# Attention block: layer norms, QKV and output projections, head-wise softmax, residual additions

A Trainium2 kernel in raw Bass, and a series of changes to it. Each change is traced through the code, then its result is given.

The tokens are cut into `NT` = 128 tiles of 128 rows, handled as `NV` = 64 pairs, and the tiles are normalised, projected by PE to keys, queries and values, mixed, projected again and passed through further layer norms. PE writes PSUM, ACT and DVE read the results out, Pool does element-wise work and reciprocal roots, and SP and ACT issue the DMAs. Before the steady loop `for p in range(2, NV - 1)` a start phase prepares the weights: `spread` copies row 0 of a weight into a PSUM bank, `even_out` subtracts it, `squares` and `totals` sum the squares, and `scale` turns each total into a power of two. In that phase the PSUM banks `ps_v`, `ps_y`, `ps_o` and `ps_s` serve several short-lived purposes each. Only semaphore waits order the engines; `spare` adds nops on PE.

## The inputs

The reference program's inputs, by name, type and shape:

~~~text
L0_attn_x: float32 [8, 2048, 512]
L0_attn_Wq: float32 [512, 512]
L0_attn_bq: float32 [512]
L0_attn_Wk: float32 [512, 512]
L0_attn_bk: float32 [512]
L0_attn_Wv: float32 [512, 512]
L0_attn_bv: float32 [512]
L0_attn_Wo: float32 [512, 512]
L0_attn_bo: float32 [512]
L0_ffn_attn_mask: bool [2048, 2048]
L0_ffn_Wg: float32 [512, 16]
L0_ffn_Wq: float32 [16, 512, 64]
L0_ffn_bq: float32 [16, 64]
L0_ffn_Wkv: float32 [16, 512, 128]
L0_ffn_bkv: float32 [16, 128]
L0_ffn_Wo: float32 [16, 64, 512]
L0_ffn_bo: float32 [512]
L0_ffn_ln_g: float32 [512]
L0_ffn_ln_b: float32 [512]
~~~

## The kernel

This version passes the check below. Parts that the changes do not touch are left out, as marked.

~~~python
from contextlib import ExitStack
import concourse.bass as bass
from concourse import mybir
F32 = mybir.dt.float32
F32R = mybir.dt.float32r
F16 = mybir.dt.float16
I32 = mybir.dt.int32
ALU = mybir.AluOpType
ACT = mybir.ActivationFunctionType
AX = mybir.AxisListType
P = 128
B, S, E = 8, 2048, 512
H = 16
D = E // H
EC = E // P
NT = B * S // P
NV = NT // 2
EPS = 1e-5
SCALE = 1.0 / float(D) ** 0.5
XS = 64.0
DMA = 16
def fused(nc, xa, xt, xr, wq, wk, wv, wo, w_row, bo, ln_g, ln_b, v_d, x_d, out):
    with ExitStack() as ctx:
        def sb(name, shape, dt=F32):
            return ctx.enter_context(nc.sbuf_tensor(name, shape, dt))
        def sem(name):
            return ctx.enter_context(nc.semaphore(name))
        def bank(name):
            return ctx.enter_context(nc.psum_tensor(name, [P, E], F32))
# ... lines 30 to 88 left out
        ps_s = ctx.enter_context(nc.psum_tensor("ps_s", [P, 2, E], F32))
        ps_o = ctx.enter_context(nc.psum_tensor("ps_o", [P, 2, E], F32))
# ... lines 91 to 94 left out
        w0_spread = sem("w0_spread")
        w_even = sem("w_even")
        b_put = sem("b_put")
        w_squared = sem("w_squared")
        w_total = sem("w_total")
        w_power = sem("w_power")
        w_scaled = sem("w_scaled")
        qk_done = sem("qk_done")
# ... lines 103 to 130 left out
        dev_put = sem("dev_put")
        xhi_done = sem("xhi_done")
        xlo_done = sem("xlo_done")
        k_ready = sem("k_ready")
# ... lines 135 to 175 left out
        raw = {"k": x1[:, 0:2, :, :].rearrange("p a b e -> p (a b) e"), "q": res[:, :, :, :].rearrange("p a b e -> p (a b) e"),
               "v": o_sb[:, :, :, :].rearrange("p a b e -> p (a b) e")}
        raw["o"] = raw["k"]
        w_0 = {"k": z[0:1, 0, 0, :], "q": z[0:1, 1, 0, :], "v": x1[0:1, 2, 0, :]}
        w0_bank = {"k": ps_v[:, :], "q": ps_q[:, :], "v": ps_s[:, 0, :]}
        xT_bank = [ps_y[:, :], ps_s[:, 1, :]]
        w_b = {"k": z[0:1, 0, 1, :], "q": z[0:1, 1, 1, :], "v": x1[0:1, 2, 1, :]}
        order = "kqvo"
        def scale_of(k):
            n = order.index(k)
            return w_scale[:, n:n + 1].bitcast(F32)
        def back_of(k):
            n = order.index(k)
            return w_back[:, n:n + 1].bitcast(F32)
        halved = {("k", 0): 1, ("k", 1): 2, ("q", 1): 3, ("v", 1): 4, ("o", 0): 5, ("o", 1): 6}
        halved_too = {("q", 0): 1, ("v", 0): 2}
        squared = {("k", "w"): 1, ("k", "b"): 2, ("q", "w"): 3, ("q", "b"): 4, ("k", 0): 5, ("k", 1): 6, ("q", 1): 7, ("q", 0): 8,
                   ("v", "w"): 9, ("v", "b"): 10, ("v", 1): 11, ("v", 0): 12, ("o", 1): 13, ("o", 0): 14}
        row_junk = {"k": (v_tok[0][0:1, :], v_tok[1][0:1, :]), "q": (q_sb[0:1, :], oT_hi[0][0:1, :, :].rearrange("p a n -> p (a n)")),
                    "v": (v_key[0][0:1, :, :].rearrange("p r d -> p (r d)"), v_key[1][0:1, :, :].rearrange("p r d -> p (r d)"))}
        taken = {"k": (0, 1), "q": (1, 0), "v": (1, 0), "o": (0, 1)}
        def nth(k, i):
            return 2 * order.index(k) + taken[k].index(i) + 1
        def total_of(k):
            n = order.index(k)
            return {"k": ps_o[:, 1, :], "q": ps_v[:, :], "v": ps_o[:, 1, :], "o": ps_y[:, :]}[k][:, n:n + 1]
        END = NT - 4
        end_z_of = [x_t[0][:, 0, :, :].rearrange("p e n -> p (e n)"), x_t[0][:, 1, :, :].rearrange("p e n -> p (e n)"),
                    x_in[0][:, 0, :], x_in[0][:, 1, :]]
        end_o_of = [o_sb[:, 0, 0, :], o_sb[:, 0, 1, :], x_in[1][:, 0, :], x_in[1][:, 1, :]]
        y_bank = {END: ps_k[:, :], END + 1: ps_q[:, :], END + 3: ps_v[:, :]}
        end_by = {END: "ADA", END + 1: "AAA", END + 2: "AAD", END + 3: "ADD"}
        def turns(t, k):
            return end_by[t][:"ABC".index(k) + 1].count("A")
        def leans(t, k):
            return (end_by[t][0] == "D") + (k == "C" and end_by[t][2] == "D")
        def late(v):
            return v >= NV - 4
        def x1_of(t):
            return x1[:, t // 2 % 3, t % 2, :]
        halves = (slice(0, 2), slice(2, 4))
        k_bank, q_bank, v_bank = {1: ps_o[:, 0, :]}, {1: ps_o[:, 1, :]}, {1: ps_y[:, :]}
        def half_of(t):
            return slice(E // 2 * (t % 2), E // 2 * (t % 2) + E // 2)
        def both(t):
            return (t | 1) + 1
        def mixed_in(t):
            return ps_s[:, :, half_of(0)] if t == NT - 1 else ps_o[:, :, half_of(t)]
        def o_turned(t):
            return (xT_hi[0], xT_lo[0], xT_16[0]) if t == END + 1 else (oT_hi[t % 2], oT_lo[t % 2], oT_16[t % 2])
        def mixed_by(t):
            return NT - 1 if t == NT - 2 else both(t)
        def pair(v):
            return 0 <= v < NV
        block = ctx.enter_context(nc.Block())
        @block.sync
        def _(sp):
            def load_x(v):
                sp.dma_start(x_in[v % 2][:, :, :], xa[v]).then_inc(x_loaded[v % 2], DMA)
            def load_xt(v):
                sp.dma_start(x_t[v % 2][:, :, :, :], xt[v]).then_inc(xt_loaded[v % 2], DMA)
            def load_r(v):
                sp.dma_start(res[:, v % 2, :, :], xr[v]).then_inc(r_loaded[v % 2], DMA)
            def load_half(k, w, i):
                sp.dma_start(raw[k][:, halves[i], :], w[:, halves[i], :]).then_inc(w_loaded[k][i], DMA)
            def rows_store(v):
                sp.wait_ge(root_done["X"], v + 1)
                if v >= 3:
                    sp.wait_ge(mr_loaded[v % 2], DMA * ((v - 1) // 2))
                sp.dma_start(x_d[v % 2], mr[v % 3][:, :, :].rearrange("p k j -> p (k j)")).then_inc(mr_stored[v % 2], DMA)
# ... lines 246 to 252 left out
            def rows_of(v):
                rows_store(v)
                rows_load(v)
            def keys_out(t):
                sp.wait_ge(kT_done, t + 1)
                if t >= 2:
                    sp.wait_ge(s_ready, t - 1)
                else:
                    sp.wait_ge(k_zeroed, 1)
                for g in range(4):
# ... lines 263 to 265 left out
            def probs_half_out(t):
                sp.wait_ge(pT_done, t + 1)
                if t >= 2:
                    sp.wait_ge(o_ready, t - 1)
                else:
                    sp.wait_ge(p_zeroed, 1)
                for c in range(2, 4):
# ... lines 273 to 275 left out
            def end_store(t):
                sp.wait_ge(end_out[t - END], 1)
                sp.dma_start(out[t // 2][:, t % 2, :], end_o_of[t - END]).then_inc(stored[t // 2 % 2], DMA)
            def values_back(t):
                sp.wait_ge(v_stored[t % 2], DMA * (t // 2 + 1))
                if t >= 2:
                    sp.wait_ge(o_ready, t - 1)
                sp.dma_start(v_key[t % 2][:, :, :],
                             v_d[t % 2].rearrange("(r w) (h d) -> (w h) r d", w=8, d=D)).then_inc(v_moved[t % 2], DMA)
            def next_x(v):
                sp.wait_ge(stats_done["X"], 2 * (v - 1))
                load_x(v)
            def next_xt(v):
                if v == 2:
                    sp.wait_ge(rows_ready, 2)
                else:
                    sp.wait_ge(xlo_done, 2 * v - 4)
                load_xt(v)
            def store(v):
                sp.wait_ge(out_done, 2 * (v + 1))
                sp.dma_start(out[v], o_sb[:, v % 2, :, :]).then_inc(stored[v % 2], DMA)
# ... lines 297 to 385 left out
        def _(pool):
            def root(k, v, scale=1.0, eps=EPS):
                pool.wait_ge(aggr_done[k], 2 * (v + 1))
                nc.gpsimd.tensor_scalar(ve[k][:, :], mv[k][:, :, 1], scale, eps, ALU.mult, ALU.add).then_inc(var_done[k], 1)
                pool.wait_ge(var_done[k], v + 1)
                nc.gpsimd.tensor_tensor(rs[k][:, v % 2, :], ve[k][:, :], minus_half[:, :], ALU.pow).then_inc(root_done[k], 1)
            def x_root(v):
                pool.wait_ge(aggr_done["X"], 2 * (v + 1))
                nc.gpsimd.tensor_scalar(ve["X"][:, :], mr[v % 3][:, 1, :], 1.0 / XS ** 2, EPS / XS ** 2, ALU.mult, ALU.add).then_inc(var_done["X"], 1)
                pool.wait_ge(var_done["X"], v + 1)
                nc.gpsimd.tensor_tensor(mr[v % 3][:, 1, :], ve["X"][:, :], minus_half[:, :], ALU.pow).then_inc(root_done["X"], 1)
# ... lines 397 to 403 left out
            def x_norm(t):
                v, j = t // 2, t % 2
                pool.wait_ge(levelled, t - 1)
                nc.gpsimd.tensor_tensor(x_t[v % 2][:, j, :, :], x_t[v % 2][:, j, :, :],
                                        mr_row[v % 2][:, :, 1, j].unsqueeze(1).to_broadcast([P, EC, P]), ALU.mult
                                        ).then_inc(centred, 1)
            def x_low(t):
                pool.wait_ge(xhi_done, 2 * (t + 1))
                nc.gpsimd.tensor_tensor(xT_lo[t % 2][:, :, :], x_t[t // 2 % 2][:, t % 2, :, :],
                                        xT_hi[t % 2][:, :, :].bitcast(F32), ALU.subtract).then_inc(xlo_done, 1)
            def half(k, i, w_16):
                pool.wait_ge(w_scaled, 2 * order.index(k) + 1)
                if k != "o":
                    pool.wait_ge(w_even, nth(k, i))
                    if i == 0:
                        pool.wait_ge(b_put, order.index(k) + 1)
                nc.gpsimd.tensor_scalar(w_16[:, halves[i], :], raw[k][:, halves[i], :], scale_of(k), 1.0, ALU.mult, ALU.mult
                                        ).then_inc(w_half, 1)
            def put_bias(k):
                pool.wait_ge(row_loaded[k], DMA)
                pool.wait_ge(w_even, nth(k, 0))
                nc.gpsimd.tensor_copy(raw[k][0:1, 0, :], w_b[k]).then_inc(b_put, 1)
            def x1_add(v, j):
                pool.wait_ge(lny_done, 2 * v + j + 1)
                nc.gpsimd.tensor_tensor(x1[:, v % 3, j, :], x1[:, v % 3, j, :], res[:, v % 2, j, :], ALU.add).then_inc(x1_done, 1)
            def z_add(v, j):
                if late(v):
                    pool.wait_ge(z_done, 2 * v + j)
                pool.wait_ge(zg_done, 2 * v + j + 1)
                nc.gpsimd.tensor_tensor(z[:, v % 2, j, :], z[:, v % 2, j, :], b_row[:, :], ALU.add).then_inc(z_done, 1)
            def out_add(v, j):
                if late(v):
                    pool.wait_ge(out_done, 2 * v + j)
                pool.wait_ge(lnz_done, 2 * v + j + 1)
                nc.gpsimd.tensor_tensor(o_sb[:, v % 2, j, :], o_sb[:, v % 2, j, :], x1[:, v % 3, j, :], ALU.add).then_inc(out_done, 1)
            def z_scale(v, j):
                pool.wait_ge(zg_done, 2 * v + j)
                pool.wait_ge(lnx_done, 2 * v + j + 1)
                nc.gpsimd.tensor_tensor(z[:, v % 2, j, :], z[:, v % 2, j, :], g_row[:, :], ALU.mult).then_inc(zg_done, 1)
            def end_root_of(k, t, scale=1.0, eps=EPS):
                i, n = t - END, "ABC".index(k) + 1
                pool.wait_ge(end_aggr[i], n)
                nc.gpsimd.tensor_scalar(end_ve[k][:, i:i + 1], end_mv[k][:, i, 1:2], scale, eps, ALU.mult, ALU.add).then_inc(end_var[i], 1)
                pool.wait_ge(end_var[i], n)
                nc.gpsimd.tensor_tensor(end_rs[k][:, i:i + 1], end_ve[k][:, i:i + 1], minus_half[:, 0:1], ALU.pow).then_inc(end_root[i], 1)
            def end_x_add(t):
                v, i = t // 2, t - END
                pool.wait_ge(end_scaled[i], turns(t, "A"))
                pool.wait_ge(r_loaded[v % 2], DMA * (v // 2 + 1))
                nc.gpsimd.tensor_tensor(x1_of(t), x1_of(t), res[:, v % 2, t % 2, :], ALU.add).then_inc(end_x[i], 1)
            def end_z_scale(t):
                i = t - END
                pool.wait_ge(end_scaled[i], turns(t, "B"))
                nc.gpsimd.tensor_tensor(end_z_of[i], end_z_of[i], g_row[:, :], ALU.mult).then_inc(end_g[i], 1)
            def end_z_add(t):
                i = t - END
                pool.wait_ge(end_g[i], 1)
                nc.gpsimd.tensor_tensor(end_z_of[i], end_z_of[i], b_row[:, :], ALU.add).then_inc(end_z[i], 1)
            def end_out_add(t):
                i = t - END
                pool.wait_ge(end_scaled[i], turns(t, "C"))
                nc.gpsimd.tensor_tensor(end_o_of[i], end_o_of[i], x1_of(t), ALU.add).then_inc(end_out[i], 1)
            def normalise(t):
                pool.wait_ge(inv_done, t + 1)
                nc.gpsimd.tensor_tensor(probs[t % 2][:, :, :, :].rearrange("p i u k -> p (i u) k"),
                                        probs[t % 2][:, :, :, :].rearrange("p i u k -> p (i u) k"),
                                        inv[t % 2][:, :, :].rearrange("p i u -> p (i u)").unsqueeze(2).to_broadcast([P, 32, H]),
                                        ALU.mult).then_inc(norm_done, 1)
# ... lines 472 to 593 left out
        def _(dve):
# ... lines 595 to 605 left out
                for j in range(2):
                    if v == 0:
                        dve.wait_ge(x_first, DMA)
                    nc.vector.bn_stats(st["X"][:, j, :], x_in[v % 2][:, j, :]).then_inc(stats_done["X"], 1)
            def x_aggr(v):
                dve.wait_ge(stats_done["X"], 2 * (v + 1))
                if v >= 4:
                    dve.wait_ge(mr_stored[(v + 1) % 2], DMA * ((v - 2) // 2))
                for j in range(2):
                    nc.vector.bn_aggr(mr[v % 3][:, 0:2, j], st["X"][:, j, :]).then_inc(aggr_done["X"], 1)
            def x_moments(v):
                x_sums(v)
                x_aggr(v)
            def first_norm(j):
                dve.wait_ge(root_done["X"], 1)
                nc.vector.tensor_scalar(x_t[0][:, j, :, :].rearrange("p e n -> p (e n)"), x_in[0][:, j, :], mr[0][:, 0, j:j + 1],
                                        mr[0][:, 1, j:j + 1], ALU.subtract, ALU.mult).then_inc(first_centred, 1)
            def first_lows(j):
                dve.wait_ge(xhi_done, 2 * j + 2)
                nc.vector.tensor_tensor(xT_lo[j][:, :, :], xT_bank[j].rearrange("p (e n) -> p e n", e=EC),
                                        xT_hi[j][:, :, :].bitcast(F32), ALU.subtract).then_inc(first_low, 1)
            def scale(k):
                n = order.index(k)
                dve.wait_ge(w_total, n + 1)
                nc.vector.tensor_scalar(w_exp[:, n:n + 1], total_of(k).bitcast(I32), 24, None, ALU.logical_shift_right
                                        ).then_inc(w_power, 1)
                dve.wait_ge(w_power, n + 1)
                nc.vector.tensor_scalar(w_scale[:, n:n + 1], w_exp[:, n:n + 1], -float(2 ** 23), 200.0 * 2 ** 23, ALU.mult, ALU.add
                                        ).then_inc(w_scaled, 1)
                nc.vector.tensor_scalar(w_back[:, n:n + 1], w_exp[:, n:n + 1], float(2 ** 23), 54.0 * 2 ** 23, ALU.mult, ALU.add
                                        ).then_inc(w_scaled, 1)
            def product_scale(to, a, b, c, done):
                dve.wait_ge(w_scaled, 2 * (order.index(b) + 1))
                nc.vector.scalar_tensor_tensor(to[:, :], back_of(a), c, back_of(b), ALU.mult, ALU.mult).then_inc(done, 1)
            def even_out(k, i):
                dve.wait_ge(w0_spread, order.index(k) + 1)
                dve.wait_ge(w_loaded[k][i], DMA)
                dve.wait_ge(w_squared, squared[k, i])
                part = raw[k][:, halves[i], :]
                nc.vector.tensor_tensor(part, part, w0_bank[k].unsqueeze(1).to_broadcast([P, 2, E]), ALU.subtract).then_inc(w_even, 1)
            def low(k, i, hi, lo):
                dve.wait_ge(w_cast, nth(k, i))
                nc.vector.scalar_tensor_tensor(lo[:, halves[i], :], raw[k][:, halves[i], :], scale_of(k),
                                               hi[:, halves[i], :].bitcast(F32), ALU.mult, ALU.subtract).then_inc(w_split, 1)
            def k_turn(t):
                dve.wait_ge(k_ready, t + 1)
# ... lines 652 to 655 left out
            def q_turn(t):
                dve.wait_ge(q_put, t + 1)
                if t >= 2:
                    dve.wait_ge(s_ready, t - 1)
                nc.vector.transpose(qT[t % 2][:, :, :].rearrange("p n h -> p h n"),
                                    q_sb[:, :].rearrange("p (h d) -> p h d", d=D)).then_inc(qT_done, 1)
            def y_in(t):
                v = t // 2
# ... lines 664 to 667 left out
                if v >= 3:
                    dve.wait_ge(out_done, 2 * (v - 3) + t % 2 + 1)
                nc.vector.scalar_tensor_tensor(x1_of(t), y_bank.get(t, ps_y[:, :]), y_back[:, 0:1], bo_row[:, :], ALU.mult, ALU.add
                                               ).then_inc(y_done, 1)
            def y_stats(t):
# ... lines 673 to 723 left out
            def z_scale(v):
                for j in range(2):
                    dve.wait_ge(lnx_done, 2 * v + j + 1)
                    nc.vector.tensor_tensor(z[:, v % 2, j, :], z[:, v % 2, j, :], g_row[:, :], ALU.mult).then_inc(zg_done, 1)
            def end_sums(k, t):
                i, n = t - END, "ABC".index(k)
                if k == "A":
                    dve.wait_ge(y_done, t + 1)
                else:
                    dve.wait_ge(end_x[i] if k == "B" else end_z[i], 1)
                nc.vector.bn_stats(end_st[k][:, i, :], end_z_of[i] if k == "C" else x1_of(t)).then_inc(end_stats[i], 1)
            def end_moments(k, t):
                i, n = t - END, "ABC".index(k)
                dve.wait_ge(end_stats[i], n + 1)
                nc.vector.bn_aggr(end_mv[k][:, i, :], end_st[k][:, i, :]).then_inc(end_aggr[i], 1)
            def z_scale_one(v, j):
                dve.wait_ge(lnx_done, 2 * v + j + 1)
                dve.wait_ge(zg_done, 2 * v + j)
                nc.vector.tensor_tensor(z[:, v % 2, j, :], z[:, v % 2, j, :], g_row[:, :], ALU.mult).then_inc(zg_done, 1)
            def z_add(v, j):
                dve.wait_ge(zg_done, 2 * v + j + 1)
                dve.wait_ge(z_done, 2 * v + j)
                nc.vector.tensor_tensor(z[:, v % 2, j, :], z[:, v % 2, j, :], b_row[:, :], ALU.add).then_inc(z_done, 1)
            def out_add(v, j):
                dve.wait_ge(lnz_done, 2 * v + j + 1)
                dve.wait_ge(out_done, 2 * v + j)
                nc.vector.tensor_tensor(o_sb[:, v % 2, j, :], o_sb[:, v % 2, j, :], x1[:, v % 3, j, :], ALU.add).then_inc(out_done, 1)
            def end_x_lean(t):
                i = t - END
                dve.wait_ge(end_aggr[i], 1)
                nc.vector.tensor_scalar(x1_of(t), x1_of(t), end_mv["A"][:, i, 0:1], None, ALU.subtract).then_inc(end_lean[i], 1)
# ... lines 755 to 761 left out
            def end_x_add(t):
                v, i = t // 2, t - END
                dve.wait_ge(end_scaled[i], turns(t, "A"))
                dve.wait_ge(r_loaded[v % 2], DMA * (v // 2 + 1))
                nc.vector.tensor_tensor(x1_of(t), x1_of(t), res[:, v % 2, t % 2, :], ALU.add).then_inc(end_x[i], 1)
            def end_z_scale(t):
                i = t - END
                dve.wait_ge(end_scaled[i], turns(t, "B"))
                nc.vector.tensor_tensor(end_z_of[i], end_z_of[i], g_row[:, :], ALU.mult).then_inc(end_g[i], 1)
            def end_z_add(t):
                i = t - END
                dve.wait_ge(end_g[i], 1)
                nc.vector.tensor_tensor(end_z_of[i], end_z_of[i], b_row[:, :], ALU.add).then_inc(end_z[i], 1)
            def end_z_lean(t):
                i = t - END
                dve.wait_ge(end_aggr[i], 2)
                nc.vector.scalar_tensor_tensor(end_z_of[i], x1_of(t), end_mv["B"][:, i, 0:1], g_row[:, :],
                                               ALU.subtract, ALU.mult).then_inc(end_g[i], 1)
# ... lines 780 to 785 left out
            def end_o_lean(t):
                i = t - END
                dve.wait_ge(end_aggr[i], 3)
                nc.vector.tensor_scalar(end_z_of[i], end_z_of[i], end_mv["C"][:, i, 0:1], None, ALU.subtract).then_inc(end_lean[i], 1)
# ... lines 790 to 797 left out
            def end_out_add(t):
                i = t - END
                dve.wait_ge(end_scaled[i], turns(t, "C"))
                nc.vector.tensor_tensor(end_o_of[i], end_o_of[i], x1_of(t), ALU.add).then_inc(end_out[i], 1)
            nc.vector.memset(oT_hi[1][:, :, :].bitcast(F32), 0.0).then_inc(own_done, 1)
            nc.vector.memset(w_sq[:, :, :], 0.0).then_inc(own_done, 1)
            x_moments(0)
            dve.wait_ge(consts, 7)
# ... lines 806 to 959 left out
        def _(act):
            def shift(k, v):
                act.wait_ge(aggr_done[k], 2 * (v + 1))
                nc.scalar.activation(nm[k][:, :], mv[k][:, :, 0], ACT.Copy, scale=-1.0).then_inc(minus_done[k], 1)
                act.wait_ge(minus_done[k], v + 1)
                act.wait_ge(root_done[k], v + 1)
                for j in range(2):
                    nc.scalar.activation(sh[k][:, v % 2, j:j + 1], nm[k][:, j:j + 1], ACT.Identity,
                                         scale=rs[k][:, v % 2, j:j + 1]).then_inc(shift_done[k], 1)
            def scaled(dst, src, k, v, j):
                act.wait_ge(shift_done[k], 2 * (v + 1))
                return nc.scalar.activation(dst, src, ACT.Identity, bias=sh[k][:, v % 2, j:j + 1], scale=rs[k][:, v % 2, j:j + 1])
            def x_high(t):
                v, j = t // 2, t % 2
                if v == 0:
                    act.wait_ge(rows_ready, j + 1)
                    act.wait_ge(ones_set, 2)
                    nc.scalar.copy(xT_bank[j][0:1, 0:P], lead[:, :]).then_inc(dev_put, 1)
                    act.wait_ge(dev_put, t + 1)
                    nc.scalar.activation(xT_hi[t][:, :, :], xT_bank[j].rearrange("p (e n) -> p e n", e=EC), ACT.Copy
                                         ).then_inc(xhi_done, 1)
                    return
                act.wait_ge(centred, t - 1)
                nc.scalar.copy(x_t[v % 2][0:1, j, 0, :], lead[:, :]).then_inc(dev_put, 1)
                act.wait_ge(dev_put, t + 1)
                act.wait_ge(v_ready, t - 1)
                nc.scalar.activation(xT_hi[t % 2][:, :, :], x_t[v % 2][:, j, :, :], ACT.Copy).then_inc(xhi_done, 1)
            def x_half(t):
                v, j = t // 2, t % 2
                x_now = x_t[v % 2][:, j, :, :] if v else xT_bank[j].rearrange("p (e n) -> p e n", e=EC)
                nc.scalar.activation(xT_16[t % 2][:, :, :], x_now, ACT.Copy).then_inc(xhi_done, 1)
            def cast(k, i, hi):
                act.wait_ge(w_scaled, 2 * order.index(k) + 1)
                if k != "o":
                    act.wait_ge(w_even, nth(k, i))
                    if i == 0:
                        act.wait_ge(b_put, order.index(k) + 1)
                nc.scalar.activation(hi[:, halves[i], :], raw[k][:, halves[i], :], ACT.Copy, scale=scale_of(k)).then_inc(w_cast, 1)
            def squares(k, i, hi):
                n = order.index(k)
                act.wait_ge(w_loaded[k][i], DMA)
                nc.scalar.activation(hi[:, halves[i], :], raw[k][:, halves[i], :], ACT.Square, accum_out=w_sq[:, n, i:i + 1]
                                     ).then_inc(w_squared, 1)
            def squares_row(k):
                n, (w_junk, b_junk) = order.index(k), row_junk[k]
                act.wait_ge(row_loaded[k], DMA)
                act.wait_ge(own_done, 2)
                nc.scalar.activation(w_junk, w_0[k], ACT.Square, scale=float(E) ** 0.5, accum_out=w_sq[0:1, n, 2:3]
                                     ).then_inc(w_squared, 1)
                nc.scalar.activation(b_junk, w_b[k], ACT.Square, accum_out=w_sq[0:1, n, 3:4]).then_inc(w_squared, 1)
            def half(k, i, w_16):
                act.wait_ge(w_scaled, 2 * order.index(k) + 1)
                nc.scalar.activation(w_16[:, halves[i], :], raw[k][:, halves[i], :], ACT.Copy, scale=scale_of(k)).then_inc(wv_half, 1)
            def q_in(t):
                act.wait_ge(q_ready, t + 1)
                if t == 0:
                    act.wait_ge(qk_done, 1)
                else:
                    act.wait_ge(qT_done, t)
                nc.scalar.activation(q_sb[:, :], q_bank.get(t, ps_q[:, :]), ACT.Copy, scale=qk_back[:, 0:1]
                                     ).then_inc(q_put, 1)
            def v_in(t):
                act.wait_ge(v_ready, t + 1)
                if t >= 2:
                    act.wait_ge(v_stored[t % 2], DMA * (t // 2))
                nc.scalar.activation(v_tok[t % 2][:, :], v_bank.get(t, ps_v[:, :]), ACT.Copy, scale=1.0 / XS
                                     ).then_inc(vtok_done, 1)
                act.wait_ge(vtok_done, t + 1)
                if t >= 2:
                    act.wait_ge(v_moved[t % 2], DMA * (t // 2))
                nc.scalar.dma_start(v_d[t % 2], v_tok[t % 2][:, :]).then_inc(v_stored[t % 2], DMA)
            def o_high(t):
                act.wait_ge(o_ready, mixed_by(t))
# ... lines 1033 to 1038 left out
            def exponent(t):
                act.wait_ge(sub_done, t + 1)
                nc.scalar.activation(probs[t % 2][:, :, :, :], probs[t % 2][:, :, :, :], ACT.Exp, scale=SCALE
                                     ).then_inc(exp_done, 1)
            def probs_out(t):
                act.wait_ge(pT_done, t + 1)
                if t >= 2:
                    act.wait_ge(o_ready, t - 1)
                else:
                    act.wait_ge(p_zeroed, 1)
                for c in range(4):
# ... lines 1050 to 1052 left out
            def y_scaled(v):
                shift("A", v)
                for j in range(2):
                    scaled(x1[:, v % 3, j, :], x1[:, v % 3, j, :], "A", v, j).then_inc(lny_done, 1)
            def x1_scaled(v):
                shift("B", v)
                for j in range(2):
                    scaled(z[:, v % 2, j, :], x1[:, v % 3, j, :], "B", v, j).then_inc(lnx_done, 1)
# ... lines 1061 to 1066 left out
            def probs_half_out(t):
                act.wait_ge(pT_done, t + 1)
                if t >= 2:
                    act.wait_ge(o_ready, t - 1)
                else:
                    act.wait_ge(p_zeroed, 1)
                for c in range(2):
# ... lines 1074 to 1076 left out
            def end_turn(k, t):
                i, n, turn = t - END, "ABC".index(k) + 1, turns(t, k)
                src = end_z_of[i] if k == "C" else x1_of(t)
                dst = {"A": x1_of(t), "B": end_z_of[i], "C": end_o_of[i]}[k]
                act.wait_ge(end_aggr[i], n)
                nc.scalar.activation(end_nm[k][:, i:i + 1], end_mv[k][:, i, 0:1], ACT.Copy, scale=-1.0).then_inc(end_minus[i], 1)
                act.wait_ge(end_minus[i], turn)
                act.wait_ge(end_root[i], n)
                nc.scalar.activation(end_sh[k][:, i:i + 1], end_nm[k][:, i:i + 1], ACT.Identity, scale=end_rs[k][:, i:i + 1]
                                     ).then_inc(end_shift[i], 1)
                act.wait_ge(end_shift[i], turn)
                if k == "C" and t < END + 2:
                    act.wait_ge(stored[0], DMA * (NV // 2 - 1))
                nc.scalar.activation(dst, src, ACT.Identity, bias=end_sh[k][:, i:i + 1], scale=end_rs[k][:, i:i + 1]
                                     ).then_inc(end_scaled[i], 1)
            nc.scalar.dma_start(z[0:1, :, :, :], w_row[:, 0:2, :, :]).then_inc(row_loaded["k"], DMA)
            nc.scalar.dma_start(x1[0:1, 2, :, :], w_row[:, 2, :, :]).then_inc(row_loaded["v"], DMA)
            act.wait_ge(consts, 1)
            nc.scalar.copy(nm["A"][:, :], minus_half[:, :])
            squares_row("k")
            squares_row("q")
            squares("k", 0, wk_hi)
            squares("k", 1, wk_hi)
            x_high(0)
            x_half(0)
            cast("k", 0, wk_hi)
            squares("q", 1, wq_hi)
            squares("q", 0, wq_hi)
            cast("k", 1, wk_hi)
            x_high(1)
            x_half(1)
            squares_row("v")
            squares("v", 1, wv_hi)
            cast("q", 1, wq_hi)
            squares("v", 0, wv_hi)
            cast("q", 0, wq_hi)
            half("q", 0, wq_16)
            cast("v", 1, wv_hi)
            cast("v", 0, wv_hi)
            half("v", 0, wv_16)
            q_in(0)
            squares("o", 1, wo_hi)
            q_in(1)
            x_high(2)
            x_half(2)
            squares("o", 0, wo_hi)
            v_in(0)
            v_in(1)
            x_high(3)
            x_half(3)
# ... lines 1127 to 1197 left out
        def _(pe):
            def project(t, k, ps, w_hi, w_lo, w_16, ready):
                x_hi, x_lo, x_16 = xT_hi[t % 2], xT_lo[t % 2], xT_16[t % 2]
                chunks = [2 * i + j for i in taken[k] for j in range(2)] if t == 0 else range(EC)
                for e in chunks:
                    if t == 0 and e % 2 == 0:
                        pe.wait_ge(w_cast, nth(k, e // 2))
                    nc.tensor.matmul(ps, x_hi[:, e, :], w_hi[:, e, :], start=e == chunks[0], stop=False)
                if t == 0:
                    pe.wait_ge(first_low, 1)
                    for e in chunks:
                        if e % 2 == 0:
                            if (k, e // 2) in halved_too:
                                pe.wait_ge(wv_half, halved_too[k, e // 2])
                            else:
                                pe.wait_ge(w_half, halved[k, e // 2])
                        nc.tensor.matmul(ps, x_lo[:, e, :], w_16[:, e, :], start=False, stop=False)
                    pe.wait_ge(xhi_done, 2)
                for e in chunks:
                    if t == 0 and e % 2 == 0:
# ... lines 1218 to 1223 left out
            def keys(t):
                if t == 0:
                    pe.wait_ge(xhi_done, 1)
                elif t == 1:
                    pe.wait_ge(first_low, 2)
                    pe.wait_ge(xhi_done, 4)
                else:
                    pe.wait_ge(xlo_done, t - 1)
                if t >= 2:
                    pe.wait_ge(kT_done, 1 if t == 2 else t)
                project(t, "k", k_bank.get(t, ps_k[:, :]), wk_hi, wk_lo, wk_16, k_ready)
            def queries(t):
                if t == 0:
                    pe.wait_ge(w_even, 4)
                if t == 1:
                    pe.wait_ge(w_power, 3)
                if t >= 2:
                    pe.wait_ge(q_put, 1 if t == 2 else t)
                project(t, "q", q_bank.get(t, ps_q[:, :]), wq_hi, wq_lo, wq_16, q_ready)
            def values(t):
                if t == 0:
                    pe.wait_ge(w_even, 6)
                if t >= 2:
                    pe.wait_ge(vtok_done, 1 if t == 2 else t)
                if t == 1:
                    pe.wait_ge(first_low, 1)
                    pe.wait_ge(xhi_done, 2)
                project(t, "v", v_bank.get(t, ps_v[:, :]), wv_hi, wv_lo, wv_16, v_ready)
            def scores(t):
                pe.wait_ge(qT_done, t + 1)
                pe.wait_ge(k_moved[t % 2], 4 * DMA * (t // 2 + 1))
                if t == 0:
                    pe.wait_ge(w_even, 6)
                elif t % 2 == 0:
                    pe.wait_ge(sub_done, t)
                to = ps_s[:, :, half_of(t)]
                for a in range(4):
                    for c in range(4):
                        n = 8 * a + 2 * c
                        for r in range(2):
                            half = slice(64 * r, 64 * r + 64)
                            mm = nc.tensor.matmul(to[32 * c:32 * c + 32, r, a * 64:a * 64 + 64],
                                                  qT[t % 2][half, n:n + 2, :].rearrange("p n h -> p (n h)"),
                                                  k_bd[half, t % 2, :, n * H:n * H + 32], start=True, stop=True,
                                                  tile_position=(64 * r, 32 * c), skip_group_check=True)
                mm.then_inc(s_ready, 1)
            def mixed(t):
# ... lines 1271 to 1280 left out
                for a in range(4):
                    for g in range(4):
                        n = 8 * (g // 2) + 2 * a + g % 2
                        for r in range(2):
                            half = slice(64 * r, 64 * r + 64)
                            mm = nc.tensor.matmul(to[32 * g:32 * g + 32, r, a * 64:a * 64 + 64],
                                                  v_key[t % 2][half, 4 * g + a, :], p_bd[half, t % 2, :, 32 * n:32 * n + 32],
                                                  start=True, stop=True, tile_position=(64 * r, 32 * g), skip_group_check=True)
                mm.then_inc(o_ready, 1)
            def output(t):
# ... lines 1291 to 1299 left out
                elif t:
                    pe.wait_ge(y_done, t)
                else:
                    pe.wait_ge(w_split, 8)
                    pe.wait_ge(w_half, halved["o", 1])
                    pe.wait_ge(vtok_done, 2)
                (o_hi, o_lo, o_16), to = o_turned(t), y_bank.get(t, ps_y[:, :])
                for a in range(EC):
                    nc.tensor.matmul(to, o_hi[:, a, :], wo_hi[:, a, :], start=a == 0, stop=False)
                for a in range(EC):
                    nc.tensor.matmul(to, o_16[:, a, :], wo_lo[:, a, :], start=False, stop=False)
                pe.wait_ge(olo_done, t + 1)
                for a in range(EC):
                    mm = nc.tensor.matmul(to, o_lo[:, a, :], wo_16[:, a, :], start=False, stop=a == EC - 1)
                mm.then_inc(y_ready, 1)
            def spare(n):
                for _ in range(n):
                    nc.tensor.nop(hint='pad', nofuse=True)
            def turn(j):
                pe.wait_ge(first_centred, j + 1)
                for e in range(EC):
                    mm = nc.tensor.matmul(xT_bank[j][:, e * P:(e + 1) * P], x_t[0][:, j, e, :], ident[:, :], start=True, stop=True)
                mm.then_inc(rows_ready, 1)
            def totals(k):
                n = order.index(k)
                parts = [("w", 2), ("b", 3), (0, 0), (1, 1)] if k != "o" else [(0, 0), (1, 1)]
                if k == "q":
                    pe.wait_ge(w_even, 2)
                if k == "v":
                    pe.wait_ge(w_power, 1)
                if k == "o":
                    pe.wait_ge(vtok_done, 2)
                for m, (what, i) in enumerate(parts):
                    pe.wait_ge(w_squared, squared[k, what])
                    mm = nc.tensor.matmul(total_of(k), one_col[:, :].to_broadcast([P, P]), w_sq[:, n, i:i + 1], start=m == 0,
                                          stop=m == len(parts) - 1, skip_group_check=True)
                mm.then_inc(w_total, 1)
            def warm(count):
                still = oT_hi[1][:, :, :].rearrange("p a n -> p (a n)").bitcast(F16)
                for _ in range(count):
                    nc.tensor.matmul(ps_k[:, :], still[:, 0:P], still[:, 0:E], start=True, stop=True)
            def spread(k):
                pe.wait_ge(row_loaded[k], DMA)
                nc.tensor.matmul(w0_bank[k], ones[:, :], w_0[k], start=True, stop=True).then_inc(w0_spread, 1)
            pe.wait_ge(own_done, 1)
            warm(9)
            pe.wait_ge(ones_set, 1)
            spread("k")
            pe.wait_ge(consts, 5)
            turn(0)
            spread("q")
            totals("k")
            spread("v")
            warm(4)
            turn(1)
            totals("q")
            keys(0)
            keys(1)
            totals("v")
            queries(0)
            spare(30)
            queries(1)
            spare(30)
            values(0)
            spare(30)
            values(1)
            scores(0)
            scores(1)
            spare(30)
            keys(2)
            spare(30)
            queries(2)
            totals("o")
            spare(30)
            keys(3)
            spare(29)
            values(2)
            spare(29)
            queries(3)
            values(3)
            for p in range(2, NV - 1):
                a, b = 2 * p, 2 * p + 1
                scores(a - 2)
                scores(b - 2)
                mixed(a - 4)
                mixed(b - 4)
                keys(a)
                queries(a)
                spare(14)
                values(a)
                spare(14)
                keys(b)
                spare(14)
                output(a - 4)
                spare(14)
                queries(b)
                values(b)
# ... lines 1397 to 1402 left out
            queries(NT - 2)
            spare(26)
            values(NT - 2)
            spare(26)
            keys(NT - 1)
            spare(26)
            queries(NT - 1)
            spare(27)
            output(NT - 6)
            scores(NT - 2)
# ... lines 1413 to 1423 left out
def build(nc, xa, xt, xr, wq, wk, wv, wo, w_row, bo, ln_g, ln_b, out):
    v_d = nc.dram_tensor("v_d", (2, P, E), F32, kind="Internal").ap()
    x_d = nc.dram_tensor("x_d", (2, P, 4), F32, kind="Internal").ap()
    fused(nc, xa, xt, xr, wq, wk, wv, wo, w_row, bo, ln_g, ln_b, v_d, x_d, out)
def kernel(**inputs):
# ... lines 1429 to 1442 left out
    laid["ln_g"], laid["ln_b"] = inputs["L0_ffn_ln_g"], inputs["L0_ffn_ln_b"]
    order = ["xa", "xt", "xr", "wq", "wk", "wv", "wo", "w_row", "bo", "ln_g", "ln_b"]
    arrays = {f"in_{n}": np.ascontiguousarray(laid[n]) for n in order}
    nc = bacc.Bacc("TRN2", target_bir_lowering=False, num_devices=1)
    args = [nc.dram_tensor(n, a.shape, mybir.dt.from_np(a.dtype), kind="ExternalInput").ap()
            for n, a in arrays.items()]
    out = nc.dram_tensor("out_0", (NV, P, 2, E), F32, kind="ExternalOutput").ap()
    build(nc, *args, out)
    got = run_bass_kernel_spmd(nc, [arrays], core_ids=[0])
    y = got.results[0]["out_0"].reshape(B, 8, 4, 2, H, 2, E)
    return np.ascontiguousarray(y.transpose(0, 4, 1, 5, 2, 3, 6)).reshape(B, S, E)
~~~

## The check

Each version is built for the chip and then run in the instruction-level simulator with its race detector on. The run must end, and the outputs must be finite and agree with the reference within bounds. A version can fail by a data race (a PSUM bank conflict among them), a semaphore race, a deadlock, NaN or inf, wrong values, a read of memory that it has not written, or a refusal by the build. The simulator fills memory that was never written with NaN and refuses most reads of bytes that still belong to an earlier tile.

## Change 1, to the kernel above

~~~diff
--- before.py
+++ after.py
@@ -198,7 +198,7 @@
             return 2 * order.index(k) + taken[k].index(i) + 1
         def total_of(k):
             n = order.index(k)
-            return {"k": ps_o[:, 1, :], "q": ps_v[:, :], "v": ps_o[:, 1, :], "o": ps_y[:, :]}[k][:, n:n + 1]
+            return ps_y[:, n:n + 1] if k == "o" else ps_o[:, 1, n:n + 1]
         END = NT - 4
         end_z_of = [x_t[0][:, 0, :, :].rearrange("p e n -> p (e n)"), x_t[0][:, 1, :, :].rearrange("p e n -> p (e n)"),
                     x_in[0][:, 0, :], x_in[0][:, 1, :]]
@@ -621,7 +621,7 @@
                 nc.vector.tensor_scalar(x_t[0][:, j, :, :].rearrange("p e n -> p (e n)"), x_in[0][:, j, :], mr[0][:, 0, j:j + 1],
                                         mr[0][:, 1, j:j + 1], ALU.subtract, ALU.mult).then_inc(first_centred, 1)
             def first_lows(j):
-                dve.wait_ge(xhi_done, 2 * j + 2)
+                dve.wait_ge(xhi_done, 2 * j + 1)
                 nc.vector.tensor_tensor(xT_lo[j][:, :, :], xT_bank[j].rearrange("p (e n) -> p e n", e=EC),
                                         xT_hi[j][:, :, :].bitcast(F32), ALU.subtract).then_inc(first_low, 1)
             def scale(k):
@@ -1323,10 +1323,6 @@
             def totals(k):
                 n = order.index(k)
                 parts = [("w", 2), ("b", 3), (0, 0), (1, 1)] if k != "o" else [(0, 0), (1, 1)]
-                if k == "q":
-                    pe.wait_ge(w_even, 2)
-                if k == "v":
-                    pe.wait_ge(w_power, 1)
                 if k == "o":
                     pe.wait_ge(vtok_done, 2)
                 for m, (what, i) in enumerate(parts):
@@ -1357,24 +1353,21 @@
             keys(1)
             totals("v")
             queries(0)
-            spare(30)
             queries(1)
-            spare(30)
             values(0)
-            spare(30)
+            spare(7)
             values(1)
             scores(0)
             scores(1)
-            spare(30)
+            spare(7)
             keys(2)
-            spare(30)
+            spare(7)
             queries(2)
             totals("o")
-            spare(30)
+            spare(7)
             keys(3)
-            spare(29)
             values(2)
-            spare(29)
+            spare(6)
             queries(3)
             values(3)
             for p in range(2, NV - 1):
~~~

The change puts q's total in `ps_o[:, 1, :]` with those of k and v, drops two waits from `totals`, lowers the `xhi_done` count in `first_lows`, and trims early `spare` calls. Two things are to be checked: whether each `scale` read of `ps_o[:, 1, :]` ends before the next `totals` writes that bank, and whether `first_lows` and `x_half` never access `xT_bank[j]` at once.

`totals("k")` writes column 0 of `ps_o[:, 1, :]`, and its last matmul raises `w_total` to 1. `scale("k")` on DVE then reads that column. PE goes on to `spread("v")`, `warm(4)`, `turn(1)` and `totals("q")`, which now writes column 1 of the same bank. The waits on that path are `row_loaded["v"]`, `first_centred, 2` from `first_norm`, and `w_squared` 3 and 4 for the first two matmuls. `squares_row("q")` raised 3 and 4 ahead of k's squares. None of these signals comes from `scale`, and no printed line puts `first_norm(1)` behind `scale("k")` on DVE. The PSUM page of the Trainium skill forbids two engines in one bank and quadrant at once, disjoint columns included, so this PE write and this DVE read collide.

`x_high(j)` brings `xhi_done` to 2j+1, and `x_half(j)`, which has no wait, reads `xT_bank[j]` next. `first_lows(j)` is released at 2j+1 and reads it too: a second fault. `scale("k")` needs from ACT only squares issued ahead of `x_high(0)`, so the collision on `ps_o` can be met first.

Verdict: it fails with a data race.

Result: the version failed with a data race.

~~~text
PsumBankConflict: PSUM bank conflict (core 0): DVE READ(ps_o) and the earlier PE WRITE(ps_o) both use PSUM bank 7, partitions 0-31, and nothing orders them: the earlier instruction is PE instruction #30 and engine DVE is only synchronized with PE instructions through #19. Two engines may not access one 2048-byte PSUM bank within the same 32-partition quadrant at the same time, reads included and whether or not their bytes overlap (here partitions 0-127 on PE and 0-127 on DVE): the bank is one single-ported RAM per partition and the hardware does not arbitrate. On trn2 the NEFF runs to completion and NRT reports TRAINIUM_NC_ERROR_TYPE_PSUM_COLLISION (NRT_EXEC_COMPLETED_WITH_ERR, code 1004), a colliding read can return corrupted data and a colliding Activation or DVE write is mostly dropped; measured for every pairing of a PE write, an Activation read or write and a DVE read or write in one block, clean across quadrants and across banks. Order the two with a semaphore wait, or put them on different banks. (neuron-cc's scheduler fences such pairs, in a pass concourse does not run; Tile serializes the accesses to each PSUM bank.)
[cut]
~~~

## Change 2, to the kernel above

~~~diff
--- before.py
+++ after.py
@@ -621,7 +621,7 @@
                 nc.vector.tensor_scalar(x_t[0][:, j, :, :].rearrange("p e n -> p (e n)"), x_in[0][:, j, :], mr[0][:, 0, j:j + 1],
                                         mr[0][:, 1, j:j + 1], ALU.subtract, ALU.mult).then_inc(first_centred, 1)
             def first_lows(j):
-                dve.wait_ge(xhi_done, 2 * j + 2)
+                dve.wait_ge(xhi_done, 2 * j + 1)
                 nc.vector.tensor_tensor(xT_lo[j][:, :, :], xT_bank[j].rearrange("p (e n) -> p e n", e=EC),
                                         xT_hi[j][:, :, :].bitcast(F32), ALU.subtract).then_inc(first_low, 1)
             def scale(k):
~~~

The change lets `first_lows(j)` start at `xhi_done` 2j+1, the count of `x_high(j)`, instead of 2j+2, the count of `x_half(j)`. Two things are to be checked: whether the DVE read of `xT_bank[j]` is kept apart from the ACT read of that bank in `x_half(j)`, and whether every later write to `ps_y` and `ps_s` waits for both readers.

On ACT `x_high(0)`, `x_half(0)`, `x_high(1)` and `x_half(1)` bring `xhi_done` to 1, 2, 3 and 4. Both calls for one j read the whole of `xT_bank[j]`: `ps_y` for j = 0 and `ps_s[:, 1, :]` for j = 1. `x_half` contains no wait, so it follows `x_high` directly. `first_lows(j)` on DVE reads the same bank, 512 columns on 128 partitions, and its one wait is on `xhi_done`.

At 2j+1 that wait is met by `x_high(j)` alone. For j = 0 the count 1 frees DVE to read `ps_y` at the moment when ACT may begin `x_half(0)` on `ps_y`. A PSUM bank serves one engine per quadrant at a time, two reads included, so the two reads are an unordered pair on that bank.

Later writers are held. `keys(1)` waits for `first_low, 2` and `xhi_done, 4` before PE reaches `values(1)`, which writes `ps_y`, and `scores(0)`, which writes `ps_s`. The collision of the two readers remains.

Verdict: it fails with a data race.

Result: the version failed with a data race.

~~~text
PsumBankConflict: PSUM bank conflict (core 0): DVE READ(ps_y) and the earlier Activation READ(ps_y) both use PSUM bank 3, partitions 0-31, and nothing orders them: the earlier instruction is Activation instruction #12 and engine DVE is only synchronized with Activation instructions through #11. Two engines may not access one 2048-byte PSUM bank within the same 32-partition quadrant at the same time, reads included and whether or not their bytes overlap (here partitions 0-127 on Activation and 0-127 on DVE): the bank is one single-ported RAM per partition and the hardware does not arbitrate. On trn2 the NEFF runs to completion and NRT reports TRAINIUM_NC_ERROR_TYPE_PSUM_COLLISION (NRT_EXEC_COMPLETED_WITH_ERR, code 1004), a colliding read can return corrupted data and a colliding Activation or DVE write is mostly dropped; measured for every pairing of a PE write, an Activation read or write and a DVE read or write in one block, clean across quadrants and across banks. Order the two with a semaphore wait, or put them on different banks. (neuron-cc's scheduler fences such pairs, in a pass concourse does not run; Tile serializes the accesses to each PSUM bank.)
[cut]
~~~

## Change 3, to the kernel above

~~~diff
--- before.py
+++ after.py
@@ -191,14 +191,12 @@
         halved_too = {("q", 0): 1, ("v", 0): 2}
         squared = {("k", "w"): 1, ("k", "b"): 2, ("q", "w"): 3, ("q", "b"): 4, ("k", 0): 5, ("k", 1): 6, ("q", 1): 7, ("q", 0): 8,
                    ("v", "w"): 9, ("v", "b"): 10, ("v", 1): 11, ("v", 0): 12, ("o", 1): 13, ("o", 0): 14}
-        row_junk = {"k": (v_tok[0][0:1, :], v_tok[1][0:1, :]), "q": (q_sb[0:1, :], oT_hi[0][0:1, :, :].rearrange("p a n -> p (a n)")),
-                    "v": (v_key[0][0:1, :, :].rearrange("p r d -> p (r d)"), v_key[1][0:1, :, :].rearrange("p r d -> p (r d)"))}
         taken = {"k": (0, 1), "q": (1, 0), "v": (1, 0), "o": (0, 1)}
         def nth(k, i):
             return 2 * order.index(k) + taken[k].index(i) + 1
         def total_of(k):
             n = order.index(k)
-            return {"k": ps_o[:, 1, :], "q": ps_v[:, :], "v": ps_o[:, 1, :], "o": ps_y[:, :]}[k][:, n:n + 1]
+            return ps_y[:, n:n + 1] if k == "o" else ps_o[:, 1, n:n + 1]
         END = NT - 4
         end_z_of = [x_t[0][:, 0, :, :].rearrange("p e n -> p (e n)"), x_t[0][:, 1, :, :].rearrange("p e n -> p (e n)"),
                     x_in[0][:, 0, :], x_in[0][:, 1, :]]
@@ -621,7 +619,7 @@
                 nc.vector.tensor_scalar(x_t[0][:, j, :, :].rearrange("p e n -> p (e n)"), x_in[0][:, j, :], mr[0][:, 0, j:j + 1],
                                         mr[0][:, 1, j:j + 1], ALU.subtract, ALU.mult).then_inc(first_centred, 1)
             def first_lows(j):
-                dve.wait_ge(xhi_done, 2 * j + 2)
+                dve.wait_ge(xhi_done, 2 * j + 1)
                 nc.vector.tensor_tensor(xT_lo[j][:, :, :], xT_bank[j].rearrange("p (e n) -> p e n", e=EC),
                                         xT_hi[j][:, :, :].bitcast(F32), ALU.subtract).then_inc(first_low, 1)
             def scale(k):
@@ -1000,13 +998,13 @@
                 act.wait_ge(w_loaded[k][i], DMA)
                 nc.scalar.activation(hi[:, halves[i], :], raw[k][:, halves[i], :], ACT.Square, accum_out=w_sq[:, n, i:i + 1]
                                      ).then_inc(w_squared, 1)
-            def squares_row(k):
-                n, (w_junk, b_junk) = order.index(k), row_junk[k]
+            def squares_row(k, hi):
+                n = order.index(k)
                 act.wait_ge(row_loaded[k], DMA)
                 act.wait_ge(own_done, 2)
-                nc.scalar.activation(w_junk, w_0[k], ACT.Square, scale=float(E) ** 0.5, accum_out=w_sq[0:1, n, 2:3]
+                nc.scalar.activation(hi[0:1, 0, :], w_0[k], ACT.Square, scale=float(E) ** 0.5, accum_out=w_sq[0:1, n, 2:3]
                                      ).then_inc(w_squared, 1)
-                nc.scalar.activation(b_junk, w_b[k], ACT.Square, accum_out=w_sq[0:1, n, 3:4]).then_inc(w_squared, 1)
+                nc.scalar.activation(hi[0:1, 1, :], w_b[k], ACT.Square, accum_out=w_sq[0:1, n, 3:4]).then_inc(w_squared, 1)
             def half(k, i, w_16):
                 act.wait_ge(w_scaled, 2 * order.index(k) + 1)
                 nc.scalar.activation(w_16[:, halves[i], :], raw[k][:, halves[i], :], ACT.Copy, scale=scale_of(k)).then_inc(wv_half, 1)
@@ -1093,8 +1091,8 @@
             nc.scalar.dma_start(x1[0:1, 2, :, :], w_row[:, 2, :, :]).then_inc(row_loaded["v"], DMA)
             act.wait_ge(consts, 1)
             nc.scalar.copy(nm["A"][:, :], minus_half[:, :])
-            squares_row("k")
-            squares_row("q")
+            squares_row("k", wk_hi)
+            squares_row("q", wq_hi)
             squares("k", 0, wk_hi)
             squares("k", 1, wk_hi)
             x_high(0)
@@ -1105,7 +1103,7 @@
             cast("k", 1, wk_hi)
             x_high(1)
             x_half(1)
-            squares_row("v")
+            squares_row("v", wv_hi)
             squares("v", 1, wv_hi)
             cast("q", 1, wq_hi)
             squares("v", 0, wv_hi)
@@ -1323,10 +1321,6 @@
             def totals(k):
                 n = order.index(k)
                 parts = [("w", 2), ("b", 3), (0, 0), (1, 1)] if k != "o" else [(0, 0), (1, 1)]
-                if k == "q":
-                    pe.wait_ge(w_even, 2)
-                if k == "v":
-                    pe.wait_ge(w_power, 1)
                 if k == "o":
                     pe.wait_ge(vtok_done, 2)
                 for m, (what, i) in enumerate(parts):
@@ -1357,24 +1351,21 @@
             keys(1)
             totals("v")
             queries(0)
-            spare(30)
             queries(1)
-            spare(30)
             values(0)
-            spare(30)
+            spare(7)
             values(1)
             scores(0)
             scores(1)
-            spare(30)
+            spare(7)
             keys(2)
-            spare(30)
+            spare(7)
             queries(2)
             totals("o")
-            spare(30)
+            spare(7)
             keys(3)
-            spare(29)
             values(2)
-            spare(29)
+            spare(6)
             queries(3)
             values(3)
             for p in range(2, NV - 1):
~~~

The change moves q's total to `ps_o[:, 1, :]`, sends `squares_row` output into the `hi` weight buffers, drops two `totals` waits, lowers the `first_lows` count and trims `spare` calls. Two things are to be checked: whether DVE reads of `ps_o[:, 1, :]` and `xT_bank[j]` never overlap another engine's access to that bank, and whether `squares` overwrites the `squares_row` output in order.

`scale("k")` reads `ps_o[:, 1, :]` after `w_total` 1, while `totals("q")` now writes that bank, and its first two matmuls wait only for `w_squared` 3 and 4. `first_lows(j)` starts at `xhi_done` 2j+1, before `x_half(j)` has read `xT_bank[j]`. Both pairs are unordered, but both lie behind `squares("k", 0, wk_hi)`: `totals("k")` needs its count 5, and `x_high(0)` follows it on ACT.

`squares_row("k", wk_hi)` writes `hi[0:1, 0, :]` and `hi[0:1, 1, :]`. `squares("k", 0, wk_hi)` then writes `hi[:, halves[i], :]` with i = 0, chunks 0 and 1 of all partitions, over both rows. ACT's waits in between are `row_loaded`, `own_done` and `w_loaded["k"][0]`; none says that `squares_row("k", wk_hi)` has finished.

For the detector, issue order does not separate the two writes of `wk_hi`, and it wants a semaphore. Both results are discarded squares that `cast` replaces, so this pair alone would not harm a chip.

Verdict: it fails with a data race.

Result: the version failed with a data race.

~~~text
RaceCondition: Single-core race (core 0)
WRITE(wk_hi) without proper synchronization with prior op WRITE(wk_hi) which is Activation instruction #4, but this WRITE is only synchronized with Activation instructions through #0.
Prior Instruction I-11209 : ACT Activation wait:S[own_done]>=2 out=[dt.float32r@wk_hi_set:[[2048, 1], [1, 512]], dt.float32@w_sq_set+2:[[16, 1], [1, 1]]] in=[dt.float32@z_set:[[2048, 1], [1, 512]], 0, 22.627416997969522, 0] func=ActivationFunctionType.Square  update:S[w_squared]++1
Current Instruction I-11216 : ACT Activation wait:S[wk_loaded0]>=16 out=[dt.float32r@wk_hi_set:[[2048, 128], [1, 1024]], dt.float32@w_sq_set:[[16, 128], [1, 1]]] in=[dt.float32@x1_set:[[3072, 128], [1, 1024]], 0, 1, 0] func=ActivationFunctionType.Square  update:S[w_squared]++1
~~~

## Change 4, to the kernel above

~~~diff
--- before.py
+++ after.py
@@ -1357,11 +1357,9 @@
             keys(1)
             totals("v")
             queries(0)
-            spare(30)
             queries(1)
-            spare(30)
             values(0)
-            spare(30)
+            spare(7)
             values(1)
             scores(0)
             scores(1)
~~~

The change removes the `spare` calls after `queries(0)` and `queries(1)` and cuts the one after `values(0)` from 30 nops to 7. Two things are to be checked: whether semaphores alone hold `queries(1)` and `values(0)` until `scale` has read the totals in `ps_o[:, 1, :]` and `ps_v`, and whether `values(1)` waits for both readers of `xT_bank[0]` in `ps_y`.

`spare(n)` issues n `nc.tensor.nop` instructions with no wait and no increment, and the PSUM page of the Trainium skill calls a nop sequencer-only and no completion signal. `queries(1)` writes `ps_o[:, 1, :]`, which held the totals of k and v; `values(0)` writes `ps_v`, which held q's. In `scale` the instruction that reads the total raises `w_power`, and `queries(1)` waits for `w_power, 3`. A count from `scale("o")` needs `w_total` 4 from `totals("o")`, which PE issues later, so 3 stands for k, q and v. `values(0)` comes after that wait and adds `w_even, 6`, which is two `even_out` calls each for k, q and v, so k's row in `ps_v` has been read as well.

`values(1)` writes `v_bank[1]`, which is `ps_y`. As `xT_bank[0]` it is read by `x_high(0)`, `x_half(0)` and `first_lows(0)`. `keys(1)`, earlier on PE, waits for `first_low, 2` and `xhi_done, 4`, and `values(1)` waits for 1 and 2 itself. ACT and DVE have left the bank without any nops.

Verdict: it passes the check.

Result: the version passed the check.
